# A change to a kernel

A Trainium2 kernel in raw Bass. Each change is traced through the code before it is run; then its result is given, and at the end why.

## The reference

~~~python
import numpy as np
import jax
import jax.numpy as jnp
def _softmax(x, axis=-1):
    return jax.nn.softmax(x, axis=axis)
def _gelu(x):
    return jax.nn.gelu(x, approximate=True)
def _silu(x):
    return jax.nn.silu(x)
def _sigmoid(x):
    return jax.nn.sigmoid(x)
def _layernorm(x, axis=-1, eps=1e-05):
    m = jnp.mean(x, axis=axis, keepdims=True)
    v = jnp.var(x, axis=axis, keepdims=True)
    return (x - m) / jnp.sqrt(v + eps)
def _scatter_add(tgt, idx, src, axis=0):
    return tgt.at[idx].add(src)
def _segment_sum(src, seg, n):
    return jax.ops.segment_sum(src, seg, n)
kernel_name = 'mk_flamingo_gated_d1_seqx_r4_fba102'
def setup_inputs(seed: int=0):
    np.random.seed(seed)
    _w = jnp.asarray
    def _rec_inputs():
        import jax
        import jax.numpy as jnp
        _rk = jax.random.key(seed)
        x = 7.22e-05 + 1 * jax.random.normal(jax.random.fold_in(_rk, 1), (2, 1024, 256), jnp.float32)
        _lenS = 1024 - jax.random.randint(jax.random.fold_in(_rk, 7), (2,), 0, max(1, 1024 // 4) + 1, jnp.int32)
        _lenS2 = 77 - jax.random.randint(jax.random.fold_in(_rk, 8), (2,), 0, max(1, 77 // 4) + 1, jnp.int32)
        _ctx_1024P = jax.random.normal(jax.random.fold_in(_rk, 11), (2, 16, 256), jnp.float32)
        _ctx_1024c = jax.random.dirichlet(jax.random.fold_in(_rk, 511), 0.3 * jnp.ones((16,), jnp.float32), (2, 77))
        _ctx_1024t = jnp.einsum('bsk,bkd->bsd', _ctx_1024c, _ctx_1024P)
        _ctx_1024t = _ctx_1024t * jax.lax.rsqrt(jnp.mean(jnp.square(_ctx_1024t)) + 1e-12) * 0.953939
        ctx_1024 = 4.13588e-05 + 0.999923 * (_ctx_1024t + 0.3 * jax.random.normal(jax.random.fold_in(_rk, 611), (2, 77, 256), jnp.float32))
        _validS = jnp.arange(1024)[None, :] < _lenS[:, None]
        _validS2 = jnp.arange(77)[None, :] < _lenS2[:, None]
        _causal = jnp.tril(jnp.ones((1024, 1024), dtype=bool))
        mask_BxS2_ik0 = jnp.where(jnp.broadcast_to(_validS2[:, :], (2, 77)), 0, 1).astype(jnp.int32)
        _g = jax.random.normal(jax.random.fold_in(_rk, 9001), (2, 1), jnp.float32)
        _g = jnp.sign(_g) * jnp.maximum(jnp.abs(_g), 1.0) + (_g == 0) * 1.0
        g_xattn = _g[0]
        g_ffn = _g[1]
        return (x, ctx_1024, mask_BxS2_ik0, g_xattn, g_ffn)
    x, ctx_1024, mask_BxS2_ik0, g_xattn, g_ffn = _rec_inputs()
    def _L0_xattn_setup():
        import jax, jax.numpy as jnp
        import numpy as np
        B, LQ, LK, D = (4, 512, 512, 256)
        H = 16
        HD = D // H
        def _split_heads(x):
            b, l, _ = x.shape
            return x.reshape(b, l, H, HD).transpose(0, 2, 1, 3)
        key = jax.random.key(seed)
        ks = jax.random.split(key, 10)
        s = 0.02
        return {'hidden_states': jax.random.normal(ks[0], (B, LQ, D), jnp.float32), 'context': jax.random.normal(ks[1], (B, LK, D), jnp.float32), 'attention_mask': jax.random.randint(ks[2], (B, LK), 0, 2, jnp.int32), 'q_w': jax.random.normal(ks[3], (D, D), jnp.float32) * s, 'q_b': jnp.zeros((D,), jnp.float32), 'k_w': jax.random.normal(ks[4], (D, D), jnp.float32) * s, 'k_b': jnp.zeros((D,), jnp.float32), 'v_w': jax.random.normal(ks[5], (D, D), jnp.float32) * s, 'v_b': jnp.zeros((D,), jnp.float32)}
    _L0_xattn_all = _L0_xattn_setup()
    _L0_xattn_in = {k: v for k, v in _L0_xattn_all.items() if k in ('q_w', 'q_b', 'k_w', 'k_b', 'v_w', 'v_b')}
    del _L0_xattn_all
    def _L0_ffn_setup():
        import jax, jax.numpy as jnp
        import numpy as np
        TOP_K = 2
        key = jax.random.key(seed)
        k1, k2, k3, k4 = jax.random.split(key, 4)
        B, N, D, E, F = (4, 512, 256, 8, 1024)
        x = jax.random.normal(k1, (B, N, D), dtype=jnp.float32)
        gate_w = jax.random.normal(k2, (D, E), dtype=jnp.float32) * D ** (-0.5)
        w1 = jax.random.normal(k3, (E, D, F), dtype=jnp.float32) * D ** (-0.5)
        w2 = jax.random.normal(k4, (E, F, D), dtype=jnp.float32) * F ** (-0.5)
        return {'x': x, 'gate_w': gate_w, 'w1': w1, 'w2': w2}
    _L0_ffn_all = _L0_ffn_setup()
    _L0_ffn_in = {k: v for k, v in _L0_ffn_all.items() if k in ('gate_w', 'w1', 'w2')}
    del _L0_ffn_all
    return {'x': x, 'ctx_1024': ctx_1024, 'mask_BxS2_ik0': mask_BxS2_ik0, 'g_xattn': g_xattn, 'g_ffn': g_ffn, 'L0_xattn_q_w': _L0_xattn_in['q_w'], 'L0_xattn_q_b': _L0_xattn_in['q_b'], 'L0_xattn_k_w': _L0_xattn_in['k_w'], 'L0_xattn_k_b': _L0_xattn_in['k_b'], 'L0_xattn_v_w': _L0_xattn_in['v_w'], 'L0_xattn_v_b': _L0_xattn_in['v_b'], 'L0_ffn_gate_w': _L0_ffn_in['gate_w'], 'L0_ffn_w1': _L0_ffn_in['w1'], 'L0_ffn_w2': _L0_ffn_in['w2']}
def reference(x, ctx_1024, mask_BxS2_ik0, g_xattn, g_ffn, L0_xattn_q_w, L0_xattn_q_b, L0_xattn_k_w, L0_xattn_k_b, L0_xattn_v_w, L0_xattn_v_b, L0_ffn_gate_w, L0_ffn_w1, L0_ffn_w2):
    import jax
    import jax.numpy as jnp
    def _L0_xattn_ref(hidden_states, context, attention_mask, q_w, q_b, k_w, k_b, v_w, v_b):
        import jax, jax.numpy as jnp
        import numpy as np
        B, LQ, LK, D = (4, 512, 512, 256)
        H = 16
        HD = D // H
        def _split_heads(x):
            b, l, _ = x.shape
            return x.reshape(b, l, H, HD).transpose(0, 2, 1, 3)
        q = _split_heads(hidden_states @ q_w.T + q_b)
        k = _split_heads(context @ k_w.T + k_b)
        v = _split_heads(context @ v_w.T + v_b)
        scores = jnp.einsum('bhqd,bhkd->bhqk', q, k) / jnp.sqrt(jnp.float32(HD))
        mask = (attention_mask > 0)[:, None, None, :]
        scores = jnp.where(mask, -jnp.inf, scores)
        probs = jax.nn.softmax(scores, axis=-1)
        ctx = jnp.einsum('bhqk,bhkd->bhqd', probs, v)
        ctx = ctx.transpose(0, 2, 1, 3).reshape(ctx.shape[0], ctx.shape[2], H * HD)
        return ctx
    def _L0_ffn_ref(x, gate_w, w1, w2):
        import jax, jax.numpy as jnp
        import numpy as np
        TOP_K = 2
        E = gate_w.shape[-1]
        gate_logits = jnp.einsum('bnd,de->bne', x, gate_w)
        gate_probs = jax.nn.softmax(gate_logits, axis=-1)
        top_k_probs, top_k_idx = jax.lax.top_k(gate_probs, TOP_K)
        top_k_weights = top_k_probs / jnp.sum(top_k_probs, axis=-1, keepdims=True)
        comb = jnp.sum(jax.nn.one_hot(top_k_idx, E, dtype=x.dtype) * top_k_weights[..., None], axis=2)
        h = jax.nn.gelu(jnp.einsum('bnd,edf->benf', x, w1))
        expert_out = jnp.einsum('benf,efd->bend', h, w2)
        output = jnp.einsum('bne,bend->bnd', comb, expert_out)
        return output
    x = x + jnp.tanh(g_xattn[0]) * _L0_xattn_ref(_layernorm(x, axis=-1), ctx_1024, mask_BxS2_ik0, L0_xattn_q_w, L0_xattn_q_b, L0_xattn_k_w, L0_xattn_k_b, L0_xattn_v_w, L0_xattn_v_b)
    x = x + jnp.tanh(g_ffn[0]) * _L0_ffn_ref(_layernorm(x, axis=-1), L0_ffn_gate_w, L0_ffn_w1, L0_ffn_w2)
    return x
_drawn_inputs = setup_inputs
def setup_inputs(seed=0):
    import zlib
    import numpy as np
    out = dict(_drawn_inputs(seed))
    spreads = {'L0_xattn_q_b': (0.0, 0.645), 'L0_xattn_k_b': (0.0, 0.8), 'L0_xattn_v_b': (0.0, 0.1)}
    factors = {}
    for name, (base, spread) in spreads.items():
        noise = np.random.default_rng([zlib.crc32(name.encode()), seed]).standard_normal(out[name].shape)
        drawn = base * np.exp(spread * noise) if base else spread * noise
        out[name] = jnp.asarray(drawn.astype(out[name].dtype))
    for name, factor in factors.items():
        out[name] = (out[name] * factor).astype(out[name].dtype)
    return out
~~~

## The kernel

This version passes the check below. Parts that the changes do not touch are left out, as marked.

~~~python
from contextlib import ExitStack
import concourse.bass as bass
from concourse import mybir
F32 = mybir.dt.float32
F16 = mybir.dt.float16
BF16 = mybir.dt.bfloat16
I32 = mybir.dt.int32
ACT = mybir.ActivationFunctionType
ALU = mybir.AluOpType
AX = mybir.AxisListType
P = 128
MB = 128
EPS = 1e-5
WSCALE = 256.0
QSCALE = 16.0
MASKED = -1.0e30
UNROLL = 4
def at(t, n=1):
    return bass.ds(t, n)
def flamingo_moe_block(nc, x, ctxT, mask, g_xattn, g_ffn, wqT, q_b, wkT, k_b, wvT, v_b, gate_w, w1, w2, out):
    B, L, D = x.shape
    LK = mask.shape[1]
    H, HD = 16, D // 16
    E, _, F = w1.shape
    NT = B * L // P
    TB = L // P
    KD = D // P
    KF = F // P
    HG = P // HD
# ... lines 30 to 33 left out
    NC = -(-HK // P)
    TAIL = HK - (NC - 1) * P
    VW = HD + 1
    CH = 3
# ... lines 38 to 44 stand in the diff
    CAP = B * L + MB
    DUMP = (E - 1) * CAP + B * L
    GT = UNROLL
    CONSTS = 11
# ... lines 49 to 56 stand in the diff
        def ps(name, shape, dt=F32):
            return ctx.enter_context(nc.psum_tensor(name, shape, dt))
        def sem(name):
            return ctx.enter_context(nc.semaphore(name))
        X = sb("X", [P, NT, D], F32)
        W = sb("W", [P, WCH + 2, 2, F], F16)
        Wf = W[:, :, :, :].rearrange("p n s f -> p (n s f)").bitcast(F32).rearrange("p (n f) -> p n f", f=F)
        We = W[:, 0:WCH, :, :].rearrange("p (e c) s f -> p e c s f", c=4)
        kbd = sb("kbd", [P, B, NG, 2, GK], F16)
# ... lines 66 to 72 stand in the diff
        att = sb("att", [P, D], F32)
        xn2 = sb("xn2", [P, GT, D], F32)
        xn2T = sb("xn2T", [P, 2, D], F32)
        wqs = sb("wqs", [P, 2, KD, D], F16)
        lent = {"probT": [probT[:, :], 0],
                "prob": [prob[:, :, :].rearrange("p a b -> p (a b)"), 0]}
        def setup_view(n, where="probT"):
            room, o = lent[where]
            lent[where][1] = o + n
            assert o + n <= room.shape[1]
            return room[:, o:o + n]
# ... lines 84 to 89 left out
        vb = setup_view(D, "prob")
        wq = setup_view(KD * D, "prob").rearrange("p (k n) -> p k n", k=KD)
        kTf = setup_view(NG * B * LK, "prob").rearrange("p (g n) -> p g n", g=NG)
        kTs = setup_view(NG * B * LK, "prob").bitcast(F16).rearrange("p (s g n) -> p s g n", s=2, g=NG)
        spare = Wf[:, WCH:WCH + 2, :].rearrange("p n f -> p (n f)")
# ... lines 95 to 117 stand in the diff
        ident16 = sb("ident16", [P, P], F16)
        before = sb("before", [P, P], BF16)
# ... lines 120 to 127 left out
        gffn = sb("gffn", [P, 1], F32)
        iota_i = xn2[:, :, :].rearrange("p a d -> p (a d)")[:, 0:2 * NB].bitcast(I32).rearrange("p (s j) -> p s j", s=2)
# ... lines 130 to 138 left out
        mv2 = sb("mv2", [P, 2, 2], F32)
        ve2 = sb("ve2", [P, 2, 1], F32)
# ... lines 141 to 170 stand in the diff
        pP = ps("pP", [P, 2, 512])
        pO = ps("pO", [P, 512])
        hbank = [pQ, pS[:, 0, :], pS[:, 1, :], pS[:, 2, :]]
        ybank = [pP[:, 0, :], pP[:, 1, :]]
        tbank = [pT[:, :], pO[:, :]]
# ... lines 176 to 182 left out
        const_made = sem("const_made")
        ident_made = sem("ident_made")
        chunk_made = sem("chunk_made")
# ... lines 186 to 221 left out
        x1_done = sem("x1_done")
# ... lines 223 to 227 left out
        row_hi = sem("row_hi")
# ... lines 229 to 241 left out
        slots_ready = sem("slots_ready")
        rows_sent = [sem(f"rows_sent{i}") for i in range(GT)]
        zero_made = sem("zero_made")
        dump_sent = sem("dump_sent")
        final_done = sem("final_done")
        blk_ready = sem("blk_ready")
        pads_sent = sem("pads_sent")
        xbT_ps = sem("xbT_ps")
        xbT_sb = sem("xbT_sb")
        h_ps = sem("h_ps")
        h_act = sem("h_act")
        h_hi = sem("h_hi")
# ... lines 254 to 267 stand in the diff
            for s in range(2 * UNROLL):
                step(s, s % UNROLL, None)
            with eng.Fori(2, NT // UNROLL) as i:
# ... lines 271 to 282 left out
        def _(sp):
# ... lines 284 to 295 left out
            def load_expert(e):
# ... lines 297 to 300 left out
                if some(e * 16):
                    sp.wait_ge(w_in[1], e * 16)
                sp.dma_start(Wf[:, at(e * 4 + 4, 2), :].rearrange("p c (f d) -> p c f d", d=D),
                             w2r[:, at(e), :, :, :].rearrange("p o c f d -> p (o c) f d")).then_inc(w_in[1], 16)
# ... lines 305 to 351 stand in the diff
            pool.memset(ident16[:, :], 0.0).then_inc(const_made, 1)
            pool.memset(neghalf[:, :], -0.5).then_inc(const_made, 1)
            pool.memset(ones[:, :], 1.0).then_inc(const_made, 1)
            pool.memset(wscale[:, :], WSCALE).then_inc(const_made, 1)
            pool.memset(before[:, :], 1.0).then_inc(const_made, 1)
            pool.memset(headm[:, :, :], 1.0).then_inc(const_made, 1)
# ... lines 358 to 375 left out
            for c in range(NC):
                pool.affine_select(out=chunkm[:, c, :], in_=chunkm[:, c, :], compare_op=ALU.is_ge, fill=0.0,
                                   base=c * P - LK * head0[c], pattern=[[-LK, CH]],
                                   channel_multiplier=1).then_inc(chunk_made, 1)
            pool.wait_ge(chunk_made, nsp + NC)
            for c in range(NC):
                pool.affine_select(out=chunkm[:, c, :], in_=chunkm[:, c, :], compare_op=ALU.is_ge, fill=0.0,
                                   base=LK * head0[c] + LK - 1 - c * P, pattern=[[LK, CH]],
                                   channel_multiplier=-1).then_inc(chunk_made, 1)
            pool.affine_select(out=before[:, :], in_=before[:, :], compare_op=ALU.is_gt, fill=0.0, base=0,
                               pattern=[[1, P]], channel_multiplier=-1).then_inc(chunk_made, 1)
            pool.iota(iota_i[:, 0, :], pattern=[[MB, NB]], base=0, channel_multiplier=0).then_inc(chunk_made, 1)
# ... lines 388 to 396 stand in the diff
                pool.tensor_scalar(ve1[:, q], mv1[:, q, 1], EPS, None, ALU.add).then_inc(ve1_done, 1)
                pool.wait_ge(ve1_done, c + 1)
# ... lines 399 to 402 left out
            for g in range(NG):
                for h in range(2):
                    pool.tensor_tensor(
                        kbd[:, 1, g, h, :].rearrange("p (h k) -> p h k", h=HG),
                        kTs[:, h, g, LK:2 * LK].rearrange("p (o k) -> p o k", o=1).broadcast_to([P, HG, LK]),
                        headm[:, :, :].broadcast_to([P, HG, LK]), ALU.mult).then_inc(kbd_done, 1)
            def stand_in_rows():
                pool.wait_ge(w_lo, WCH)
                pool.memset(zrows, 0.0).then_inc(zero_made, 1)
                pool.memset(upto[:, :, :], 1.0).then_inc(zero_made, 1)
# ... lines 413 to 424 stand in the diff
                if isinstance(s, int) and s == NT + 2:
                    stand_in_rows()
                if grp is not None and u == 3:
# ... lines 428 to 433 stand in the diff
                t = s
                if live(t):
                    n = pool.snap(t + 1)
                    pool.wait_ge(const_made, CONSTS)
# ... lines 438 to 457 left out
                if isinstance(s, int) and s == NT + 2 * UNROLL - 2:
                    for t in range(NT - GT, NT):
                        pool.wait_ge(row_hi, t + 1)
                        pool.tensor_tensor(rows_late[:, t % GT, D:2 * D], xn2[:, t % GT, :], rows_late[:, t % GT, 0:D],
                                           ALU.subtract).then_inc(row_lo, 1)
                if grp is not None and u == 3:
# ... lines 464 to 482 stand in the diff
            act.dma_start(kb[:, :], k_b).then_inc(small_in, 16)
            act.dma_start(gains[:, 0:1], g_xattn.rearrange("(o d) -> o d", o=1).broadcast_to([P, 1])).then_inc(gains_in, 16)
            act.dma_start(gains[:, 1:2], g_ffn.rearrange("(o d) -> o d", o=1).broadcast_to([P, 1])).then_inc(gains_in, 16)
# ... lines 486 to 500 left out
            def step(s, u, grp):
# ... lines 502 to 574 left out
                if isinstance(s, int) and s == NT + 2 * UNROLL - 2:
                    for t in range(NT - GT, NT):
                        act.wait_ge(o_ps, NT)
                        act.wait_ge(xn2_ready, t + 1)
                        act.activation(rows_late[:, t % GT, 0:D], xn2[:, t % GT, :], ACT.Copy).then_inc(row_hi, 1)
            attention_steps(act, step)
            def gelu(j, a):
                for q in range(NQ):
                    act.wait_ge(h_ps, j * NQ + q + 1)
                    if some(j * NQ + q + 1 - NS):
# ... lines 585 to 605 stand in the diff
            for g in range(NG):
                for k in range(KD):
                    mm = pe.matmul(pQ[:, g * B * LK:(g + 1) * B * LK], wk[:, k, g * P:(g + 1) * P], cT[:, k, :],
                                   start=(k == 0), stop=(k == KD - 1))
            mm.then_inc(k_ps, 1)
            for b in range(B):
                for k in range(KD):
                    mm = pe.matmul(pS[0:LK, b, 0:D], cT[:, k, b * LK:(b + 1) * LK], wv[:, k, :],
# ... lines 614 to 629 left out
            def step(s, u, grp):
# ... lines 631 to 717 left out
                if live(t):
# ... lines 719 to 725 left out
                    for bank, col, g, h0, nh in PARTS:
# ... lines 727 to 729 left out
                        for qs, ks in ((0, 0), (0, 1), (1, 0)):
                            mm = pe.matmul(dst, qT[:, a, qs, g, :],
# ... lines 732 to 737 left out
            ereg = pe.alloc_register("block_expert")
            def load_x(j, a, i):
# ... lines 740 to 749 stand in the diff
                e = pe.snap(ereg, min_val=0, max_val=E - 1)
                pe.wait_ge(xbT_sb, j + 1)
                for q in range(NQ):
                    if some(j * NQ + q + 1 - NS):
                        pe.wait_ge(h_act, j * NQ + q + 1 - NS)
                    for f in range(QF * q, QF * (q + 1)):
                        dst = hbank[a * NQ + q][:, (f % QF) * MB:(f % QF + 1) * MB]
                        for n, (k, ws, xp) in enumerate([(k, ws, xp) for k in range(KD)
                                                         for ws, xp in ((0, 0), (0, 1), (1, 0))]):
                            mm = pe.matmul(dst, We[:, at(e), k, ws, f * P:(f + 1) * P].rearrange("p o n -> p (o n)"),
                                           xbT[:, a, xp, k, :], start=(n == 0), stop=(n == 3 * KD - 1))
                    mm.then_inc(h_ps, 1)
            def down(j, a):
                pe.reg_load(ereg, blk[0:1, 0, at(j)])
                e = pe.snap(ereg, min_val=0, max_val=E - 1)
                if some(j - 1):
                    pe.wait_ge(y_sb, j - 1)
                for q in range(NQ):
# ... lines 768 to 780 stand in the diff
            up(0, 0)
# ... lines 782 to 794 left out
        def _(dve):
# ... lines 796 to 818 left out
            def wide(v):
                return v.rearrange("p (t o) -> p t o", o=1).broadcast_to([P, GT, E])
# ... lines 821 to 825 left out
                dve.tensor_tensor(rt["shift"][:, :, :], lg, wide(rv["max"][:, :]), ALU.subtract).then_inc(route_done, 1)
            def select_experts(g, t0):
# ... lines 828 to 830 left out
                def done(ins):
                    nonlocal n
                    n += 1
                    ins.then_inc(route_done, 1)
                def after():
                    dve.wait_ge(route_done, base + n)
# ... lines 837 to 848 left out
                done(dve.tensor_tensor(R["eq"][:, :, :], R["p"][:, :, :], wide(V["m1"][:, :]), ALU.is_equal))
# ... lines 850 to 856 left out
                done(dve.scalar_tensor_tensor(out=R["p2"][:, :, :], in0=oh1, scalar=-2.0, in1=R["p"][:, :, :],
                                              op0=ALU.mult, op1=ALU.add))
# ... lines 859 to 861 left out
                done(dve.tensor_tensor(R["eq"][:, :, :], R["p2"][:, :, :], wide(V["m2"][:, :]), ALU.is_equal))
# ... lines 863 to 868 left out
                after()
                dve.tensor_tensor(pick16[:, :, :], oh1, oh2, ALU.add).then_inc(pick_ready, 1)
                done(dve.tensor_tensor(V["ws"][:, :], V["m1"][:, :], V["m2"][:, :], ALU.add))
                after()
# ... lines 873 to 881 stand in the diff
                n = SELECT
                oh1 = chosen[:, 0, at(t0, GT), :]
                oh2 = chosen[:, 1, at(t0, GT), :]
                def done(ins):
                    nonlocal n
                    n += 1
                    ins.then_inc(route_done, 1)
                def after():
                    dve.wait_ge(route_done, base + n)
                dve.wait_ge(rank_ps, g + 1)
                done(dve.tensor_tensor(R["rank"][:, :, :], pT[:, 0:GT * E].rearrange("p (t e) -> p t e", t=GT),
                                       count[:, :].rearrange("p (o e) -> p o e", o=1).broadcast_to([P, GT, E]), ALU.add))
                after()
                dve.tensor_tensor(count[:, :], pT[:, GT * E:(GT + 1) * E], count[:, :], ALU.add).then_inc(rank_used, 1)
                dve.wait_ge(rank_used, g + 1)
                done(dve.tensor_tensor(R["rank"][:, :, :], R["rank"][:, :, :],
                                       eoff[:, :].rearrange("p (o e) -> p o e", o=1).broadcast_to([P, GT, E]), ALU.add))
                after()
# ... lines 900 to 912 stand in the diff
                    dve.wait_ge(xnT_ps, t - 1)
                dve.tensor_scalar(xn[:, a, :], X[:, at(t), :].rearrange("p o d -> p (o d)"),
                                  mv1[:, at(t), 0], rstd1[:, at(t)], ALU.subtract,
                                  ALU.mult).then_inc(xn_ready, 1)
# ... lines 917 to 939 left out
            def step(s, u, grp):
# ... lines 941 to 1034 left out
                        statistics(c)
                if grp is not None and u == 1:
# ... lines 1037 to 1051 stand in the diff
            dve.wait_ge(max_done, 2 * NT + 1)
            blkdone(dve.tensor_copy(padi[:, :], padrow[:, :]))
            fin(dve.tensor_reduce(nblk[:, :], over[:, :, :], AX.X, ALU.add))
# ... lines 1055 to 1061 stand in the diff
                chain += 1
# ... lines 1063 to 1088 stand in the diff
                if some(j * NQ - NQ):
# ... lines 1090 to 1095 stand in the diff
                    if some(j * NQ + q + 1 - NS):
                        dve.wait_ge(h_used, j * NQ + q + 1 - NS)
                    n = a * NQ + q
                    dve.tensor_copy(hidS[:, n, 0, :], hid[:, n, :]).then_inc(h_hi, 1)
                    dve.wait_ge(h_hi, j * NQ + q + 1)
                    dve.tensor_tensor(hidS[:, n, 1, :], hid[:, n, :], hidS[:, n, 0, :], ALU.subtract).then_inc(h_lo, 1)
            xb_copy(0, 0)
            xb_copy(1, 1)
# ... lines 1104 to 1129 stand in the diff
    from concourse.bass_utils import run_bass_kernel_spmd as run
    def laid(a):
# ... lines 1132 to 1134 left out
    given = {
# ... lines 1136 to 1147 left out
        "w1": laid(inputs["L0_ffn_w1"]),
        "w2": laid(inputs["L0_ffn_w2"]),
# ... lines 1150 to 1156 stand in the diff
~~~

## The check

Each version is built for the chip and then run in the instruction-level simulator with its race detector on. The run must end, and the outputs must be finite and agree with the reference within bounds. A version can fail by a data race, a semaphore race, a deadlock, NaN or inf, wrong values, a read of memory that it has not written, or a refusal by the build. The simulator fills memory that was never written with NaN and refuses most reads of bytes that still belong to an earlier tile.

## Change 1, to the kernel above

~~~diff
--- before.py
+++ after.py
@@ -38,7 +38,9 @@
     head0 = [min(P * c // LK, H - CH) for c in range(NC)]
     PARTS = [(0, 0, 0, 0, 6), (1, 0, 0, 6, 2), (1, 2 * LK, 1, 0, 4), (2, 0, 1, 4, 4)]
     NB = 2 * B * L // MB + E - 1
-    MH = MB // P
+    RW = 2 * D + 2 + 2 * E
+    TOK = slice(2 * D, 2 * D + 2)
+    WTS = slice(2 * D + 2, RW)
     QF = 512 // MB
     NQ = KF // QF
     NS = 2 * NQ
@@ -49,8 +51,7 @@
     POOL_LOW = (1,)
     WCH = 4 * E
     LG = PARTS[-1][1] + PARTS[-1][4] * LK
-    xs = nc.dram_tensor("token_rows", [E * CAP, 2 * D], F16).ap()
-    ys = nc.dram_tensor("expert_out", [NB * MB, D], F32).ap()
+    xs = nc.dram_tensor("token_rows", [E * CAP, RW // 2], I32).ap()
     with ExitStack() as ctx:
         def sb(name, shape, dt):
             return ctx.enter_context(nc.sbuf_tensor(name, shape, dt))
@@ -66,7 +67,7 @@
         vbd = sb("vbd", [P, B, NC, CH * VW], F32)
         prob = sb("prob", [P, 2, HK], F32)
         probT = sb("probT", [P, NC * P], F32)
-        rows = sb("rows", [P, GT, 2 * D], F16)
+        rows = sb("rows", [P, GT, RW], F16)
         xn = sb("xn", [P, 2, D], F32)
         xnT = sb("xnT", [P, 2, 2, KD, P], F16)
         qT = sb("qT", [P, 2, 2, NG, P], F16)
@@ -95,23 +96,21 @@
         lent["spare"] = [spare, 0]
         over = setup_view(E * NT, "spare").rearrange("p (e k) -> p e k", e=E)
         cum = setup_view(E * E, "spare").rearrange("p (e k) -> p e k", e=E)
-        cd = setup_view(2 * NT * E, "spare").rearrange("p (c t e) -> p c t e", c=2, t=NT)
-        past = setup_view(NB * E, "spare")[0:1, :].rearrange("p (j e) -> p j e", j=NB)
+        past = setup_view(NB * E, "spare").rearrange("p (j e) -> p j e", j=NB)
+        owner = setup_view(NB * E, "spare").rearrange("p (j e) -> p j e", j=NB)
         pastc = setup_view(NB * E, "spare")[0:1, :].rearrange("p (j e) -> p j e", j=NB)
-        zrows = setup_view(MH * D, "spare").bitcast(F16).rearrange("p (h d) -> p h d", h=MH)
-        cdr = setup_view(2 * NT, "spare").rearrange("p (c t) -> p c t", c=2)
-        cslot = setup_view(2 * NT, "spare").rearrange("p (c t) -> p c t", c=2)
+        zrows = setup_view(RW // 2, "spare").bitcast(F16)
+        weighed = setup_view(NB * E, "spare").rearrange("p (j e) -> p j e", j=NB)
         upto = setup_view(E * E, "spare").rearrange("p (e k) -> p e k", e=E)
         bexp = setup_view(NB, "spare")[0:1, :]
         brow = setup_view(2 * NB, "spare")[0:1, :].rearrange("p (s j) -> p s j", s=2)
         hid = lent["prob"][0][:, 0:NS * 512].rearrange("p (q n) -> p q n", q=NS)
         hidS = kbd[:, :, :, :, :].rearrange("p b g s n -> p (b g s n)")[:, 0:NS * 2 * 512].rearrange(
             "p (q s n) -> p q s n", q=NS, s=2)
-        xb = rows[:, 0:2 * MH, :].rearrange("p (a h) d -> p a h d", a=2)
-        xbT = probT[:, 0:2 * D * MH].bitcast(F16).rearrange("p (a s k n) -> p a s k n", a=2, s=2, k=KD)
-        rows_late = probT[:, 0:GT * D].bitcast(F16).rearrange("p (t d) -> p t d", t=GT)
-        yb = xn2[:, 0:2 * MH, :].rearrange("p (a h) d -> p a h d", a=2)
-        picks = spare.rearrange("p (t c d) -> p t c d", c=2, d=D)
+        xb = rows[:, 0:2, :]
+        xbT = probT[:, 0:2 * D].bitcast(F16).rearrange("p (a s k n) -> p a s k n", a=2, s=2, k=KD)
+        rows_late = probT[:, 0:GT * RW // 2].bitcast(F16).rearrange("p (t d) -> p t d", t=GT)
+        yb = xn2[:, 0:2, :]
         gate = sb("gate", [P, KD, E], F32)
         ident = sb("ident", [P, P], F32)
         wscale = sb("wscale", [P, 1], F32)
@@ -141,30 +140,29 @@
         rstd2 = sb("rstd2", [P, 2, 1], F32)
         logit = sb("logit", [P, NT, E], F32)
         rt = {n: sb("rt_" + n, [P, GT, E], F32) for n in
-              ("shift", "exp", "p", "eq", "c", "p2", "rank", "s1", "s2")}
+              ("shift", "exp", "p", "eq", "c", "p2", "rank", "s1", "s2", "w1", "w2")}
         rv = {n: sb("rv_" + n, [P, GT], F32) for n in
               ("max", "sum", "rsum", "m1", "f1", "m2", "f2", "ws", "rws")}
         chosen = sb("chosen", [P, 2, NT, E], BF16)
         pick16 = sb("pick16", [P, GT, E], BF16)
-        comb = sb("comb", [P, 2, NT], F32)
-        slot = sb("slot", [P, 2, NT], F32)
+        comb = sb("comb", [P, 2, GT], F32)
+        slot = sb("slot", [P, 2, GT], F32)
+        tokens = sb("tokens", [P, NT], I32)
+        blk_tok = sb("blk_tok", [P, NB], I32)
+        blk_w = sb("blk_w", [P, NB], F32)
         sloti_late = sb("sloti_late", [P, 2, GT], I32)
         sloti = sb("sloti", [P, 2, GT], I32)
         count = sb("count", [P, E], F32)
         desc = sb("desc", [P, E], F32)
         eoff = sb("eoff", [P, E], F32)
         kstep = sb("kstep", [P, NT], F32)
-        jstep = sb("jstep", [1, NB], F32)
+        jstep = sb("jstep", [P, NB], F32)
         nblk = sb("nblk", [P, E], F32)
         end = sb("end", [P, E], F32)
-        delta = sb("delta", [P, 2, E], F32)
         coef = sb("coef", [1, E], F32)
         blk = sb("blk", [1, 2, NB], I32)
         padrow = sb("padrow", [1, E], F32)
         padi = sb("padi", [1, E], I32)
-        csloti = sb("csloti", [P, 2, NT], I32)
-        part = xn
-        res = qT[:, :, :, :, :].rearrange("p a s g n -> p a (s g n)").bitcast(F32)
         pT = ps("pT", [P, 512])
         pQ = ps("pQ", [P, 512])
         pS = ps("pS", [P, 3, 512])
@@ -254,14 +252,14 @@
         h_lo = sem("h_lo")
         h_used = sem("h_used")
         y_sb = sem("y_sb")
-        picked = sem("picked")
-        part_done = sem("part_done")
-        res_done = sem("res_done")
+        tokens_made = sem("tokens_made")
+        share_done = sem("share_done")
+        row_meta = sem("row_meta")
+        meta_done = sem("meta_done")
         w_in = [sem(f"w_in{i}") for i in range(2)]
         xb_in = [sem(f"xb_in{i}") for i in range(2)]
         y_out = [sem(f"y_out{i}") for i in range(2)]
-        out_sent = [sem(f"out_sent{i}") for i in range(2)]
-        pick_in = [sem(f"pick_in{i}") for i in range(4)]
+        x1_sent = sem("x1_sent")
         def some(count):
             return not isinstance(count, int) or count > 0
         def attention_steps(eng, step):
@@ -305,47 +303,29 @@
             load_expert(0)
             with sp.Fori(1, E) as e:
                 load_expert(e)
+            outr = out[0:B * L, :].rearrange("(t p) d -> p t d", p=P)
+            for t in range(NT):
+                sp.wait_ge(x1_done, t + 1)
+                sp.dma_start(outr[:, t, :], X[:, t, :]).then_inc(x1_sent, 16)
             sp.wait_ge(blk_ready, 1)
-            sp.wait_ge(dump_sent, 16)
+            sp.wait_ge(dump_sent, 32)
             r = sp.alloc_register("row")
             for e in range(E):
                 sp.reg_load(r, padi[0:1, e:e + 1])
-                sp.dma_start(xs[at(sp.snap(r, min_val=0, max_val=(E - 1) * CAP + B * L), MB), :].rearrange(
-                    "(h p) d -> p h d", p=P), zrows).then_inc(pads_sent, 16)
+                sp.dma_start(xs[at(sp.snap(r, min_val=0, max_val=(E - 1) * CAP + B * L), MB), :], zrows.bitcast(I32)).then_inc(pads_sent, 16)
             sp.wait_ge(pads_sent, 16 * E)
             sp.wait_ge(blk_ready, 3)
             for k in range(GT):
                 sp.wait_ge(rows_sent[k], 32 * (NT // GT))
-            def load_block(j, a):
-                if some(j - 1):
-                    n = sp.snap(j - 1)
-                    sp.wait_ge(const_made, CONSTS)
-                    sp.wait_ge(xbT_ps, n)
-                sp.reg_load(r, blk[0:1, 1, at(j)])
-                sp.dma_start(xb[:, a, :, :], xs[at(sp.snap(r, min_val=0, max_val=DUMP), MB), :].rearrange(
-                    "(h p) d -> p h d", p=P)).then_inc(xb_in[a], 16)
-            def store_block(j, a):
-                n = sp.snap(j + 1)
-                sp.wait_ge(const_made, CONSTS)
-                sp.wait_ge(y_sb, n)
-                sp.dma_start(ys[at(j * MB, MB), :].rearrange("(h p) d -> p h d", p=P), yb[:, a, :, :]).then_inc(y_out[a], 16)
-            load_block(0, 0)
-            load_block(1, 1)
-            load_block(2, 0)
-            with sp.Fori(0, (NB - 3) // 2) as i:
-                for a in range(2):
-                    load_block(i * 2 + a + 3, (a + 1) % 2)
-                    store_block(i * 2 + a, a)
-            for j in range(NB - 3, NB):
-                store_block(j, j % 2)
-            outr = out.rearrange("b (t p) d -> p (b t) d", p=P)
-            with sp.Fori(0, NT // 2) as i:
-                for a in range(2):
-                    sp.wait_ge(res_done, i * 2 + a + 1)
-                    sp.dma_start(outr[:, at(i * 2 + a), :].rearrange("p o d -> p (o d)"),
-                                 res[:, a, :]).then_inc(out_sent[a], 16)
+            for j in range(NB):
+                if j > 1:
+                    sp.wait_ge(xbT_ps, j - 1)
+                    sp.wait_ge(meta_done, 3 * (j - 1))
+                sp.reg_load(r, blk[0:1, 1, j:j + 1])
+                sp.dma_start(xb[:, j % 2, :].bitcast(I32), xs[at(sp.snap(r, min_val=0, max_val=DUMP), MB), :]).then_inc(xb_in[j % 2], 16)
+            sp.wait_ge(x1_sent, 16 * NT)
             for a in range(2):
-                sp.wait_ge(out_sent[a], NT // 2 * 16)
+                sp.wait_ge(y_out[a], 16 * ((NB + 1 - a) // 2))
         @block.gpsimd
         def _(pool):
             pool.memset(ident[:, :], 0.0).then_inc(const_made, 1)
@@ -388,9 +368,10 @@
             pool.iota(iota_i[:, 1, :], pattern=[[1, NB]], base=0, channel_multiplier=0).then_inc(chunk_made, 1)
             pool.wait_ge(chunk_made, nsp + 2 * NC + 3)
             pool.tensor_copy(kstep[:, :], iota_i[:, 0, 0:NT]).then_inc(chunk_made, 1)
-            pool.tensor_copy(jstep[:, :], iota_i[0:1, 1, :]).then_inc(chunk_made, 1)
+            pool.tensor_copy(jstep[:, :], iota_i[:, 1, :]).then_inc(chunk_made, 1)
             pool.tensor_scalar(desc[:, :], iota_i[:, 1, 0:E], -1.0, float(E), ALU.mult, ALU.add).then_inc(chunk_made, 1)
             pool.tensor_scalar(eoff[:, :], iota_i[:, 1, 0:E], float(CAP), None, ALU.mult).then_inc(chunk_made, 1)
+            pool.iota(tokens[:, :], pattern=[[P, NT]], base=0, channel_multiplier=1).then_inc(tokens_made, 1)
             def inverse_deviation(c):
                 q = slice(c * NT // 4, (c + 1) * NT // 4)
                 pool.wait_ge(mv1_done, (c + 1) * NT // 4)
@@ -413,12 +394,15 @@
                 pool.wait_ge(zero_made, 2)
                 pool.affine_select(out=upto[:, :, :], in_=upto[:, :, :], compare_op=ALU.is_ge, fill=0.0, base=0,
                                    pattern=[[1, E], [-1, E]], channel_multiplier=0).then_inc(zero_made, 1)
-                pool.dma_start(xs[DUMP:DUMP + MB, :].rearrange("(h p) d -> p h d", p=P), zrows).then_inc(dump_sent, 16)
+                pool.iota(zrows[:, TOK].bitcast(I32), pattern=[[0, 1]], base=B * L, channel_multiplier=1).then_inc(zero_made, 1)
+                pool.wait_ge(zero_made, 4)
+                pool.dma_start(xs[DUMP:DUMP + MB, :], zrows.bitcast(I32)).then_inc(dump_sent, 16)
+                pool.dma_start(out[B * L:B * L + P, :], zrows[:, 0:2 * D].bitcast(F32)).then_inc(dump_sent, 16)
             def scatter(k, slots, rows):
                 for c in range(2):
                     pool.indirect_dma_start(
                         out=xs[:, :], out_offset=bass.IndirectOffsetOnAxis(ap=slots[:, c, k:k + 1], axis=0),
-                        in_=rows[:, k, :], in_offset=None).then_inc(rows_sent[k], 16)
+                        in_=rows[:, k, :].bitcast(I32), in_offset=None).then_inc(rows_sent[k], 16)
             def step(s, u, grp):
                 last = isinstance(grp, int) and grp == NT // GT - 1
                 group = (sloti_late, rows_late) if last else (sloti, rows)
@@ -428,6 +412,7 @@
                     t0 = s - (2 * UNROLL + 3)
                     pool.wait_ge(row_lo, t0 + GT)
                     pool.wait_ge(slots_ready, grp + 1)
+                    pool.wait_ge(row_meta, grp * 2 + 2)
                     pool.tensor_tensor(held[:, :], neghalf[:, 0:1], neghalf[:, 0:1], ALU.mult)
                     scatter(0, *group)
                     scatter(1, *group)
@@ -464,19 +449,16 @@
                     scatter(2, *group)
                     scatter(3, *group)
             attention_steps(pool, step)
-            pool.wait_ge(final_done, 7)
-            pool.wait_ge(pads_sent, 16 * E)
-            for a in range(2):
-                pool.wait_ge(y_out[a], 16 * ((NB + 1 - a) // 2))
-            def gather(t, a):
-                for c in range(2):
-                    pool.indirect_dma_start(
-                        out=picks[:, a, c, :], out_offset=None, in_=ys[:, :],
-                        in_offset=bass.IndirectOffsetOnAxis(ap=csloti[:, c, t:t + 1], axis=0)).then_inc(pick_in[a], 16)
-            for t in range(NT):
-                if some(t - 3):
-                    pool.wait_ge(res_done, t - 3)
-                gather(t, t % 4)
+            pool.wait_ge(x1_sent, 16 * NT)
+            pool.wait_ge(dump_sent, 32)
+            for j in range(NB):
+                pool.wait_ge(y_sb, j + 1)
+                pool.wait_ge(meta_done, 3 * (j + 1))
+                if j > 0:
+                    pool.wait_ge(y_out[(j - 1) % 2], 16 * ((j + 1) // 2))
+                pool.indirect_dma_start(
+                    out=out[:, :], out_offset=bass.IndirectOffsetOnAxis(ap=blk_tok[:, j:j + 1], axis=0),
+                    in_=yb[:, j % 2, :], in_offset=None, compute_op=ALU.add).then_inc(y_out[j % 2], 16)
         @block.scalar
         def _(act):
             act.dma_start(qb[:, :], q_b).then_inc(small_in, 16)
@@ -585,21 +567,17 @@
                         act.wait_ge(h_lo, j * NQ + q + 1 - NS)
                     act.activation(hid[:, a * NQ + q, :], hbank[a * NQ + q][:, 0:512], ACT.Gelu_apprx_tanh,
                                    scale=1.0 / WSCALE).then_inc(h_act, 1)
-            def y_copy(j, a, i):
+            def y_copy(j):
                 act.wait_ge(h_used, (j + 1) * NQ)
-                if some(i * 16):
-                    act.wait_ge(y_out[a], i * 16)
-                act.activation(yb[:, a, :, :].rearrange("p h d -> p (h d)"), ybank[a][:, 0:MH * D], ACT.Copy).then_inc(y_sb, 1)
+                act.wait_ge(meta_done, 3 * (j + 1))
+                if j > 1:
+                    act.wait_ge(y_out[j % 2], 16 * (j // 2))
+                act.activation(yb[:, j % 2, :], ybank[j % 2][:, 0:D], ACT.Copy, scale=blk_w[:, j:j + 1]).then_inc(y_sb, 1)
             gelu(0, 0)
-            gelu(1, 1)
-            y_copy(0, 0, 0)
-            gelu(2, 0)
-            y_copy(1, 1, 0)
-            with act.Fori(0, (NB - 3) // 2) as i:
-                for u in range(2):
-                    gelu(i * 2 + u + 3, (u + 1) % 2)
-                    y_copy(i * 2 + u + 2, u % 2, i + u // 2 + 1)
-            y_copy(NB - 1, (NB - 1) % 2, (NB - 1) // 2)
+            for j in range(1, NB):
+                gelu(j, j % 2)
+                y_copy(j - 1)
+            y_copy(NB - 1)
         @block.tensor
         def _(pe):
             pe.wait_ge(kv_in, 64)
@@ -740,10 +718,8 @@
                 pe.wait_ge(xb_in[a], (i + 1) * 16)
                 if some(j - 1):
                     pe.wait_ge(xbT_sb, j - 1)
-                for h in range(MH):
-                    for n in range(2 * KD):
-                        mm = pe.transpose(tbank[a].bitcast(F16)[:, n * MB + h * P:n * MB + (h + 1) * P],
-                                          xb[:, a, h, n * P:(n + 1) * P], ident16[:, :])
+                for n in range(2 * KD):
+                    mm = pe.transpose(tbank[a].bitcast(F16)[:, n * MB:(n + 1) * MB], xb[:, a, n * P:(n + 1) * P], ident16[:, :])
                 mm.then_inc(xbT_ps, 1)
             def up(j, a):
                 pe.reg_load(ereg, blk[0:1, 0, at(j)])
@@ -768,13 +744,10 @@
                     pe.wait_ge(h_lo, j * NQ + q + 1)
                     for f in range(QF * q, QF * (q + 1)):
                         for hp, ws in ((0, 0), (1, 0), (0, 1)):
-                            for h in range(MH):
-                                mm = pe.matmul(ybank[a][:, h * D:(h + 1) * D],
-                                               hidS[:, a * NQ + q, hp, (f % QF) * MB + h * P:(f % QF) * MB + (h + 1) * P],
-                                               We[:, at(e), 2 + f // (KF // 2), ws, f % (KF // 2) * D:(f % (KF // 2) + 1) * D
-                                                  ].rearrange("p o n -> p (o n)"),
-                                               start=(f + hp + ws + h == 0),
-                                               stop=(f == KF - 1 and ws == 1 and h == MH - 1), skip_group_check=True)
+                            mm = pe.matmul(ybank[a][:, 0:D], hidS[:, a * NQ + q, hp, (f % QF) * MB:(f % QF + 1) * MB],
+                                           We[:, at(e), 2 + f // (KF // 2), ws, f % (KF // 2) * D:(f % (KF // 2) + 1) * D
+                                              ].rearrange("p o n -> p (o n)"),
+                                           start=(f + hp + ws == 0), stop=(f == KF - 1 and ws == 1))
                     mm.then_inc(h_used, 1)
             load_x(0, 0, 0)
             load_x(1, 1, 0)
@@ -873,9 +846,12 @@
                 done(dve.reciprocal(V["rws"][:, :], V["ws"][:, :]))
                 after()
                 for c, m in enumerate(("m1", "m2")):
-                    done(dve.scalar_tensor_tensor(out=comb[:, c, at(t0, GT)], in0=V[m][:, :], scalar=gffn[:, 0:1],
+                    done(dve.scalar_tensor_tensor(out=comb[:, c, :], in0=V[m][:, :], scalar=gffn[:, 0:1],
                                                   in1=V["rws"][:, :], op0=ALU.mult, op1=ALU.mult))
                 assert n == SELECT, n
+                after()
+                dve.tensor_tensor(R["w1"][:, :, :], oh1, wide(comb[:, 0, :]), ALU.mult).then_inc(share_done, 1)
+                dve.tensor_tensor(R["w2"][:, :, :], oh2, wide(comb[:, 1, :]), ALU.mult).then_inc(share_done, 1)
             def give_slots(g, t0):
                 R = rt
                 base = g * 26
@@ -900,13 +876,17 @@
                 done(dve.tensor_tensor(R["s1"][:, :, :], R["rank"][:, :, :], oh1, ALU.mult))
                 done(dve.tensor_tensor(R["s2"][:, :, :], R["rank"][:, :, :], oh2, ALU.mult))
                 after()
-                done(dve.tensor_reduce(slot[:, 0, at(t0, GT)], R["s1"][:, :, :], AX.X, ALU.add))
-                done(dve.tensor_reduce(slot[:, 1, at(t0, GT)], R["s2"][:, :, :], AX.X, ALU.add))
-                after()
+                done(dve.tensor_reduce(slot[:, 0, :], R["s1"][:, :, :], AX.X, ALU.add))
+                done(dve.tensor_reduce(slot[:, 1, :], R["s2"][:, :, :], AX.X, ALU.add))
                 last = isinstance(g, int) and g == NT // GT - 1
-                if not last:
-                    dve.wait_ge(row_hi, t0 + GT)
-                dve.tensor_scalar((sloti_late if last else sloti)[:, :, :], slot[:, :, at(t0, GT)], 0.0, None, ALU.add).then_inc(slots_ready, 1)
+                rec = rows_late if last else rows
+                dve.wait_ge(row_hi, t0 + GT)
+                dve.wait_ge(share_done, g * 2 + 2)
+                dve.wait_ge(tokens_made, 1)
+                dve.tensor_copy(rec[:, :, TOK].bitcast(I32), tokens[:, at(t0, GT)].rearrange("p (t o) -> p t o", o=1)).then_inc(row_meta, 1)
+                dve.tensor_tensor(rec[:, :, WTS].bitcast(F32), R["w1"][:, :, :], R["w2"][:, :, :], ALU.add).then_inc(row_meta, 1)
+                after()
+                dve.tensor_scalar((sloti_late if last else sloti)[:, :, :], slot[:, :, :], 0.0, None, ALU.add).then_inc(slots_ready, 1)
                 assert n == 26, n
             def normalise(t, a):
                 if some(t - 1):
@@ -1037,15 +1017,15 @@
                     select_experts(grp, s - (2 * UNROLL + 1))
             attention_steps(dve, step)
             nfin = 1
-            def fin(ins):
+            def fin(ins, n=1):
                 nonlocal nfin
-                nfin += 1
+                nfin += n
                 ins.then_inc(final_done, 1)
                 dve.wait_ge(final_done, nfin)
             def blkdone(ins):
                 ins.then_inc(blk_ready, 1)
             dve.wait_ge(w_lo, WCH)
-            dve.wait_ge(zero_made, 3)
+            dve.wait_ge(zero_made, 4)
             fin(dve.tensor_tensor(over[:, :, :], count[:, :].rearrange("p (e o) -> p e o", o=1).broadcast_to([P, E, NT]),
                                   kstep[:, :].rearrange("p (o k) -> p o k", o=1).broadcast_to([P, E, NT]), ALU.is_gt))
             dve.tensor_tensor(padrow[:, :], count[0:1, :], eoff[0:1, :], ALU.add).then_inc(max_done, 1)
@@ -1055,7 +1035,7 @@
             fin(dve.tensor_tensor(cum[:, :, :], nblk[:, :].rearrange("p (o e) -> p o e", o=1).broadcast_to([P, E, E]),
                                   upto[:, :, :], ALU.mult))
             fin(dve.tensor_reduce(end[:, :], cum[:, :, :], AX.X, ALU.add))
-            j_wide = jstep[:, :].rearrange("p (j o) -> p j o", o=1).broadcast_to([1, NB, E])
+            j_wide = jstep[:, :].rearrange("p (j o) -> p j o", o=1).broadcast_to([P, NB, E])
             chain = 2 * NT + 1
             def link(ins):
                 nonlocal chain
@@ -1063,26 +1043,19 @@
                 ins.then_inc(max_done, 1)
                 dve.wait_ge(max_done, chain)
             link(dve.tensor_tensor(past[:, :, :], j_wide,
-                                   end[0:1, :].rearrange("p (o e) -> p o e", o=1).broadcast_to([1, NB, E]), ALU.is_ge))
+                                   end[:, :].rearrange("p (o e) -> p o e", o=1).broadcast_to([P, NB, E]), ALU.is_ge))
             link(dve.memset(coef[:, E - 1:E], float(DUMP)))
             link(dve.tensor_scalar(coef[:, 0:E - 1], nblk[0:1, 0:E - 1], -float(MB), float(CAP), ALU.mult, ALU.add))
-            link(dve.tensor_reduce(bexp, past[:, :, 0:E - 1], AX.X, ALU.add))
-            link(dve.tensor_tensor(pastc[:, :, :], past[:, :, :],
+            link(dve.tensor_reduce(bexp, past[0:1, :, 0:E - 1], AX.X, ALU.add))
+            link(dve.tensor_tensor(pastc[:, :, :], past[0:1, :, :],
                                    coef[:, :].rearrange("p (o e) -> p o e", o=1).broadcast_to([1, NB, E]), ALU.mult))
             blkdone(dve.tensor_copy(blk[:, 0, :], bexp))
             link(dve.tensor_reduce(brow[:, 0, :], pastc[:, :, :], AX.X, ALU.add))
-            link(dve.scalar_tensor_tensor(out=brow[:, 1, :], in0=jstep[:, :], scalar=float(MB), in1=brow[:, 0, :],
+            link(dve.scalar_tensor_tensor(out=brow[:, 1, :], in0=jstep[0:1, :], scalar=float(MB), in1=brow[:, 0, :],
                                           op0=ALU.mult, op1=ALU.add))
             blkdone(dve.tensor_scalar(blk[:, 1, :], brow[:, 1, :], float(DUMP), None, ALU.min))
-            link(dve.tensor_tensor(delta[:, 0, :], end[:, :], nblk[:, :], ALU.subtract))
-            link(dve.scalar_tensor_tensor(out=delta[:, 1, :], in0=delta[:, 0, :], scalar=float(MB), in1=eoff[:, :],
-                                          op0=ALU.mult, op1=ALU.subtract))
-            for c in range(2):
-                link(dve.tensor_tensor(cd[:, c, :, :], chosen[:, c, :, :],
-                                       delta[:, 1, :].rearrange("p (o e) -> p o e", o=1).broadcast_to([P, NT, E]), ALU.mult))
-            link(dve.tensor_reduce(cdr[:, :, :], cd[:, :, :, :], AX.X, ALU.add))
-            fin(dve.tensor_tensor(cslot[:, :, :], cdr[:, :, :], slot[:, :, :], ALU.add))
-            fin(dve.tensor_copy(csloti[:, :, :], cslot[:, :, :]))
+            dve.tensor_scalar(owner[:, :, 0], past[:, :, 0], -1.0, 1.0, ALU.mult, ALU.add).then_inc(final_done, 1)
+            fin(dve.tensor_tensor(owner[:, :, 1:E], past[:, :, 0:E - 1], past[:, :, 1:E], ALU.subtract), 2)
             assert nfin == 7, nfin
             def xb_copy(j, a):
                 dve.wait_ge(xbT_ps, j + 1)
@@ -1090,6 +1063,10 @@
                     dve.wait_ge(h_ps, j * NQ - NQ)
                 dve.tensor_copy(xbT[:, a, :, :, :].rearrange("p s k n -> p (s k n)"),
                                 tbank[a].bitcast(F16)[:, 0:2 * KD * MB]).then_inc(xbT_sb, 1)
+                dve.tensor_copy(blk_tok[:, j:j + 1], xb[:, a, TOK].bitcast(I32)).then_inc(meta_done, 1)
+                dve.tensor_tensor(weighed[:, j, :], xb[:, a, WTS].bitcast(F32), owner[:, j, :], ALU.mult).then_inc(meta_done, 1)
+                dve.wait_ge(meta_done, 3 * j + 2)
+                dve.tensor_reduce(blk_w[:, j:j + 1], weighed[:, j, :], AX.X, ALU.add).then_inc(meta_done, 1)
             def split(j, a):
                 for q in range(NQ):
                     dve.wait_ge(h_act, j * NQ + q + 1)
@@ -1104,26 +1081,10 @@
             split(0, 0)
             xb_copy(2, 0)
             split(1, 1)
-            with dve.Fori(0, (NB - 3) // 2) as i:
-                for u in range(2):
-                    xb_copy(i * 2 + u + 3, (u + 1) % 2)
-                    split(i * 2 + u + 2, u % 2)
+            for j in range(2, NB - 1):
+                xb_copy(j + 1, (j + 1) % 2)
+                split(j, j % 2)
             split(NB - 1, (NB - 1) % 2)
-            def combine(t, a, r, i):
-                dve.wait_ge(pick_in[a], (i + 1) * 32)
-                if some((i * 2 + a // 2) * 16):
-                    dve.wait_ge(out_sent[r], (i * 2 + a // 2) * 16)
-                xt = X[:, at(t), :].rearrange("p o d -> p (o d)")
-                dve.scalar_tensor_tensor(out=part[:, r, :], in0=picks[:, a, 0, :], scalar=comb[:, 0, at(t)], in1=xt,
-                                         op0=ALU.mult, op1=ALU.add).then_inc(part_done, 1)
-                dve.wait_ge(part_done, t + 1)
-                dve.scalar_tensor_tensor(out=res[:, r, :], in0=picks[:, a, 1, :], scalar=comb[:, 1, at(t)],
-                                         in1=part[:, r, :], op0=ALU.mult, op1=ALU.add).then_inc(res_done, 1)
-            for t in range(4):
-                combine(t, t, t % 2, 0)
-            with dve.Fori(1, NT // 4) as i:
-                for a in range(4):
-                    combine(i * 4 + a, a, a % 2, i)
 def kernel(**inputs):
     import numpy as np
     import concourse.bacc as bacc
@@ -1150,7 +1111,7 @@
     }
     args = [nc.dram_tensor("in_" + n, a.shape, mybir.dt.from_np(a.dtype), kind="ExternalInput").ap()
             for n, a in given.items()]
-    out = nc.dram_tensor("out_0", given["x"].shape, F32, kind="ExternalOutput").ap()
+    out = nc.dram_tensor("out_0", [given["x"][..., 0].size + P, given["x"].shape[-1]], F32, kind="ExternalOutput").ap()
     flamingo_moe_block(nc, *args, out)
     r = run(nc, [{"in_" + n: a for n, a in given.items()}], core_ids=[0])
-    return r.results[0]["out_0"]
+    return r.results[0]["out_0"][:given["x"][..., 0].size].reshape(given["x"].shape)
~~~

### Trace

1. Hunks, in order.
- Constants: `MH` goes; `RW = 2*D+2+2*E`, `TOK`, `WTS` come. `xs` becomes I32 `[E*CAP, RW//2]`; `ys` goes.
- `rows` widens to RW. The `spare` views are re-cut: `owner`, `weighed` new, `past` on all partitions, `cd`, `cdr`, `cslot` gone. `rows_late`, `xb`, `xbT`, `yb` are re-cut.
- `w1`, `w2`, `tokens`, `blk_tok`, `blk_w` new; `comb`, `slot` shrink to GT; `jstep` on 128 partitions.
- Semaphores `tokens_made`, `share_done`, `row_meta`, `meta_done`, `x1_sent` are added.
- SP: stores X to `out`, waits `dump_sent` 32, unrolled block loads, final `y_out` wait.
- Pool: `tokens` iota, token ids in `zrows`, zero of the dump rows of `out`, `row_meta` wait, accumulating scatters replace the gathers.
- ACT: `y_copy` scales by `blk_w`. PE: `h` loops removed. DVE: shares, metadata, `owner`, block metadata; `combine` removed. Host: `out` has P more rows, sliced off.

2. Sizes. B=2, L=1024, D=256, E=8, NT=16, NB=32+7=39, RW=512+2+16=530. TOK starts at byte 1024 and WTS at byte 1028; both are multiples of 4, so the I32 and F32 bitcasts are element-aligned. A row is 1060 bytes, 265 words. `spare` holds 2*1024=2048 words. Used: over 128, cum 64, past, owner, pastc and weighed 4*312=1248, zrows 265, upto 64, bexp 39, brow 78: total 1886. It fits. `probT` holds NC*P=1280 words (HK=1232, NC=10); `rows_late` takes 4*265=1060 and `xbT` 512. Both fit. SBUF growth is about 144+256+64+156+156-192-64-128 = 392 bytes, small.

3. Are the token ids right? `tokens[p,t] = 128*t + p`; `outr` is `"(t p) d -> p t d"`, the same numbering. The values stay at or below 2175, exact through VectorE's fp32. DVE waits `tokens_made` 1 before reading.

4. Could the metadata write into `rows` overtake the previous group's scatter, still reading? `dve.wait_ge(row_hi, t0 + GT)` holds until ACT has written columns 0:D of all four rows of this group. ACT's lines for that are left out; any ACT write of row k that is safe against the old scatter follows that scatter's completion, so DVE is behind it too. TOK and WTS are disjoint from the hi and lo columns. On the other side Pool waits `row_meta` at grp*2+2, which is two increments per group, plus `row_lo` and `slots_ready`, before `scatter`.

5. Last group: DVE now waits `row_hi` 16 where it did not before. Is there a cycle? ACT writes `rows_late` at step NT+6=22 after `o_ps` 16 and `xn2_ready` up to 16. Both belong to tile work before the routing: `select_experts` for t0=12 runs at s=21 on logits, which need `xn2`. The Pool scatter of that group is at s=23. The exact step of `give_slots` is in left-out lines, but neither printed ACT wait needs its result. Nothing printed closes a cycle. `o_ps` 16 also covers the probT overlap for DVE through `row_hi`.

6. Shares. `after()` precedes the `w1` and `w2` writes, so `comb` has landed; `share_done` g*2+2 orders the sum in `give_slots`. Reuse of `comb`, `slot`, `w1`, `w2` by the next group follows reads on the same engine, and `route_done` waits stand between. The counted `done` calls are unchanged, so SELECT and 26 hold. `sloti` is written after `after()`, with both reduces done.

7. Zero rows. `zero_made`: memset, memset, wait 2, affine_select 3, iota 4, wait 4, then two DMAs. The iota writes 2048+p over zeros. DVE waits 4. Both DMAs add 16 to `dump_sent`; every wait is for the full 32, so no partial mixture can meet it. The second DMA moves 512 f16 = 256 f32 zeros per row into `out` rows 2048..2175.

8. SP order. X tiles are stored after `x1_done` t+1, 16 DMAs on `x1_sent`, waited only at 256. Does the SP wait starve attention? Expert loads are issued before it, and the pads need `blk_ready`, later anyway. The lines that raise `x1_done` are left out; the name and the in-place X used by the old `combine` fit one increment per tile.

9. DVE tail. `past` is written from `jstep` and `end`, both on 128 partitions. `owner[0]=1-past[0]`, `owner[e]=past[e-1]-past[e]`: one-hot for a used block. For a block past the end it is all zero. final_done: start 1, over 2, nblk 3, cum 4, end 5, then two owner writes give 7 with `n=2`; the assert holds. `max_done` loses only its final links.

10. Block loop on SP. j=0 and 1 load at once. j=2 waits `xbT_ps` 1 and `meta_done` 3: transposes and metadata reads of block 0 are done before `xb[:,0]` is rewritten. j=20 waits 19 and 57; j=38 waits 37 and 111. DVE in `xb_copy(j)` sees the DMA through `xbT_ps` j+1, which PE raises after `xb_in`. `meta_done` reads 3j+2 before the reduce: j=0 needs 2, j=1 needs 5, with one producer. `blk_tok`, `blk_w`, `weighed` have a separate part per j.

11. Loops. DVE: xb_copy 0, 1, split 0, xb_copy 2, split 1, then j=2..37 gives xb_copy 3..38 and split 2..37, then split 38; each once. ACT: gelu j then y_copy j-1, j=1..38, then y_copy 38. PE's `down(j)` waits `y_sb` j-1. Does y_copy depend on a scatter that depends on y_copy? y_copy(2) waits `y_out[0]` 16, from scatter 0, which needs `y_sb` 1. No cycle. y_copy(38) waits `y_out[0]` 16*19=304: blocks 0..36 even, 19 of them.

12. Accumulating scatters. The Trainium skill's DMA page warns that accumulates on the same bytes lose data in flight together. At j Pool waits `y_out[(j-1)%2]` at 16*((j+1)//2): j=1 needs y_out[0]=16; j=2 needs y_out[1]=16; j=38 needs y_out[1]=304 = 19 odd blocks. Each waits for the whole preceding DMA, so they are serial. `x1_sent` 256 and `dump_sent` 32 order the base values.

13. The same page demands unique destination indices within one DMA. An expert's real rows are distinct tokens, because the two picks differ. Pad rows start at `count+eoff`, and zrows row p carries 2048+p, so the pads within a block are distinct. A dump block reads 128 distinct dump ids. Weights in pads are zero, so finite values times zero are added.

14. Values. Block weight = sum of (w1+w2)*owner, the share of that expert, with `gffn` as before. `ACT.Copy` with a `[P,1]` scale is a form the ScalarE page allows (per-partition pointer scale); the source is PSUM fp32. An fp32 accumulate issued from GpSimd is SWDGE, which the page requires.

15. PE. With MB=128, MH was 1, so `start` and `stop` are unchanged: start once at f=0, hp=0, ws=0; stop at f=7, ws=1. Each ybank holds one group in its bank. Dropping `skip_group_check` leaves one start and one stop on the same region. The transposes fill 4*128 f16, the 512 that `xb_copy` reads.

16. End. SP waits `y_out[0]` 320 and `y_out[1]` 304, all 39 scatters. The host slices rows 0..2047 and reshapes.

17. Weighing. No fault is met. The riskiest access is the accumulate into `out`; `pool.wait_ge(y_out[(j - 1) % 2], 16 * ((j + 1) // 2))` with the `x1_sent` and `dump_sent` waits closes it. What remains uncertain is the left-out step of `give_slots` and builder acceptance of the unrolled snaps. The forecast is a pass.

Verdict before the run: it passes the check (chance of passing: 80 in 100).

### Result

The version passed the check. It also gave the right result on a Trainium2 chip.

## Why change 1 passed

A near version produced NaN or inf:

~~~text
NonfiniteError: rows has 14 nan elements, 0.02063679245283019%
~~~

From that version to this one:

~~~diff
--- before.py
+++ after.py
@@ -52,5 +52,5 @@
     WCH = 4 * E
     LG = PARTS[-1][1] + PARTS[-1][4] * LK
-    xs = nc.dram_tensor("token_rows", [E * CAP, RW], F16).ap()
+    xs = nc.dram_tensor("token_rows", [E * CAP, RW // 2], I32).ap()
     with ExitStack() as ctx:
         def sb(name, shape, dt):
@@ -313,5 +313,5 @@
             for e in range(E):
                 sp.reg_load(r, padi[0:1, e:e + 1])
-                sp.dma_start(xs[at(sp.snap(r, min_val=0, max_val=(E - 1) * CAP + B * L), MB), :], zrows).then_inc(pads_sent, 16)
+                sp.dma_start(xs[at(sp.snap(r, min_val=0, max_val=(E - 1) * CAP + B * L), MB), :], zrows.bitcast(I32)).then_inc(pads_sent, 16)
             sp.wait_ge(pads_sent, 16 * E)
             sp.wait_ge(blk_ready, 3)
@@ -323,5 +323,5 @@
                     sp.wait_ge(meta_done, 3 * (j - 1))
                 sp.reg_load(r, blk[0:1, 1, j:j + 1])
-                sp.dma_start(xb[:, j % 2, :], xs[at(sp.snap(r, min_val=0, max_val=DUMP), MB), :]).then_inc(xb_in[j % 2], 16)
+                sp.dma_start(xb[:, j % 2, :].bitcast(I32), xs[at(sp.snap(r, min_val=0, max_val=DUMP), MB), :]).then_inc(xb_in[j % 2], 16)
             sp.wait_ge(x1_sent, 16 * NT)
             for a in range(2):
@@ -397,5 +397,5 @@
                 pool.iota(zrows[:, TOK].bitcast(I32), pattern=[[0, 1]], base=B * L, channel_multiplier=1).then_inc(zero_made, 1)
                 pool.wait_ge(zero_made, 4)
-                pool.dma_start(xs[DUMP:DUMP + MB, :], zrows).then_inc(dump_sent, 16)
+                pool.dma_start(xs[DUMP:DUMP + MB, :], zrows.bitcast(I32)).then_inc(dump_sent, 16)
                 pool.dma_start(out[B * L:B * L + P, :], zrows[:, 0:2 * D].bitcast(F32)).then_inc(dump_sent, 16)
             def scatter(k, slots, rows):
@@ -403,5 +403,5 @@
                     pool.indirect_dma_start(
                         out=xs[:, :], out_offset=bass.IndirectOffsetOnAxis(ap=slots[:, c, k:k + 1], axis=0),
-                        in_=rows[:, k, :], in_offset=None).then_inc(rows_sent[k], 16)
+                        in_=rows[:, k, :].bitcast(I32), in_offset=None).then_inc(rows_sent[k], 16)
             def step(s, u, grp):
                 last = isinstance(grp, int) and grp == NT // GT - 1
~~~

Each row packs fp32 expert weights and an int32 token id behind 512 fp16 columns. The easiest break was moving those bytes under the wrong dtype. The code keeps them right by declaring `xs` as `RW // 2` I32 words and using `in_=rows[:, k, :].bitcast(I32)` in the scatter and `xb[:, j % 2, :].bitcast(I32)` in the load.

The near version moved the same bytes as F16 and stopped with "rows has 14 nan elements, 0.02063679245283019%". The percentage gives 14 of 67840 = 128 × 530, one row slot over all partitions. The message names `rows`, which the scatter reads, while a block load reads `token_rows` and only writes `rows`; so the scatter raised it. The NaNs are likely low halves of fp32 weights: a token id up to 2047 reads as a finite fp16 value in both halves.

The deciding rule comes from the message and the repair together: the simulator tests an operand that a DMA reads for non-finite values in the dtype of the view through which it is read. As I32 the bits are not judged as floats. Compute reads each field separately: `xb[:, a, WTS].bitcast(F32)`, `xb[:, a, TOK].bitcast(I32)`, and transposes of columns 0 to 511 only.

The accumulate's order is held by `pool.wait_ge(y_out[(j - 1) % 2], 16 * ((j + 1) // 2))`, as the DMA page requires.

The trace in hindsight. The forecast was right. Steps 12 and 13 decided the ordering and index risks: 19 odd blocks give 304 before scatter 38, and destination ids are distinct within a block. Step 16 recounts to 320 and 304, all 39 scatters.

The trace missed the risk that the near version shows. Step 2 tested only the alignment of the packed fields, and no step asked how fp32 bits look to a DMA typed F16.

Step 4 rested on left-out ACT waits, step 5 on the unseen place of `give_slots`, and step 8 on the unseen increments of `x1_done`. The pass settles these for the simulator, and the correct chip result agrees. It also settles the doubt in step 17 about the builder.

To carry over. When a change packs fp32 or integer fields into an fp16 row, check the dtype of the view through which every DMA that moves the whole row reads it, because this simulator tests the bits as that dtype, and check that compute reads each field through its own view.
